# A change to a kernel

A Trainium2 kernel in raw Bass. Each change is traced through the code before it is run; then its result is given, and at the end why.

## The inputs

The reference program's inputs, by name, type and shape:

~~~text
x: float32 [1024, 512]
src: int32 [17408]
dst: int32 [17408]
L0_gnn_weight: float32 [512, 512]
L0_gnn_bias: float32 [512]
L0_ffn_gate_w: float32 [512, 16]
L0_ffn_gate_b: float32 [16]
L0_ffn_w1: float32 [16, 512, 1024]
L0_ffn_b1: float32 [16, 1024]
L0_ffn_w2: float32 [16, 1024, 512]
L0_ffn_b2: float32 [16, 512]
L0_ffn_gamma: float32 [16, 512]
L0_ffn_beta: float32 [16, 512]
L1_gnn_gate_W: float32 [512, 4]
L1_gnn_gate_b: float32 [4]
L1_gnn_Wl: float32 [4, 2, 512, 512]
L1_gnn_bl: float32 [4, 2, 512]
L1_gnn_Wr: float32 [4, 2, 512, 512]
L1_ffn_controller: float32 [512, 16, 4]
L1_ffn_f1: float32 [512, 16, 4, 32]
L1_ffn_f2: float32 [16, 4, 32, 512]
~~~

## The kernel

This version passes the check below. Parts that the changes do not touch are left out, as marked.

~~~python
from contextlib import ExitStack
import concourse.bass as bass
import concourse.mybir as mybir
P = 128
ALU = mybir.AluOpType
ACT = mybir.ActivationFunctionType
AX = mybir.AxisListType
F32 = mybir.dt.float32
F16 = mybir.dt.float16
FR = mybir.dt.float32r
I32 = mybir.dt.int32
N, D = 1024, 512
TT, DC = N // P, D // P
# ... lines 14 to 39 left out
def rsqrt_steps(dve, step, out, var, eps, half, tmp):
    step(dve.tensor_scalar(half, var, eps, None, ALU.add))
    dve.tensor_scalar(tmp.bitcast(I32), half.bitcast(I32), 1, None, ALU.logical_shift_right)
    step(dve.tensor_scalar(half, half, -0.5, None, ALU.mult))
    step(dve.tensor_scalar(out.bitcast(I32), tmp.bitcast(I32), -1.0, float(0x5F3759DF), ALU.mult, ALU.add))
    for _ in range(3):
        if len(out.shape) == 2 and out.shape[1] == 1:
            step(dve.tensor_scalar(tmp, out, out, half, ALU.mult, ALU.mult))
        else:
            step(dve.tensor_tensor(tmp, out, out, ALU.mult))
            step(dve.tensor_tensor(tmp, tmp, half, ALU.mult))
        step(dve.scalar_tensor_tensor(out, tmp, 1.5, out, ALU.add, ALU.mult))
def row_stats(dve, st, t):
    return dve.bn_stats(st.stats[:, t, :], st.x[:, t, :])
def load_x(eng, st, part):
    for t in range(part, TT, 2):
        eng.dma_start(st.x[:, t, :], st.x_dram[t * P:(t + 1) * P, :]).then_inc(st.x_in[t // 2], 16)
def x_stats(dve, step, st, number, first=0, end=TT):
# ... lines 58 to 60 left out
        ins = row_stats(dve, st, t)
    step(ins)
def norm_stats(dve, step, st, first=0, end=TT):
    these = slice(first, end)
    for t in range(first, end):
        ins = dve.bn_aggr(st.mv[:, t, :], st.stats[:, t, :])
    step(ins)
    rsqrt_steps(dve, step, st.rstd[:, these], st.mv[:, these, 1], LN_EPS, st.half[:, these], st.tmp[:, these])
def norm_tile(dve, st, xn, t):
    return dve.tensor_scalar(xn[:, t, :], st.x[:, t, :], st.mv[:, t, 0:1], st.rstd[:, t:t + 1],
                             ALU.subtract, ALU.mult)
# ... lines 72 to 74 left out
        ins = pe.matmul(ps, left(a, i), right(b, i), start=start and u == 0, stop=stop and u == len(terms) - 1, **kw)
# ... lines 76 to 89 left out
class Persistent:
    def __init__(self, kit, ctx, graph_ctx):
# ... lines 92 to 98 left out
        self.half = sb("half", [P, TT])
        self.tmp = sb("tmp", [P, TT])
# ... lines 101 to 111 left out
def turn_tile(pe, ps, st, t, xn_ready, xnT_ready, xnT_turned, there=0):
# ... lines 113 to 117 left out
        ins = pe.transpose(ps[:, t % 2, c * P:(c + 1) * P], st.xn[:, t, c * P:(c + 1) * P], st.ident[:, :])
    ins.then_inc(xnT_turned, 1)
def take_tile(act, ps, st, t, xnT_ready, xnT_turned):
    act.wait_ge(xnT_turned, t + 1)
    act.activation(st.xnT[:, :, t * P:(t + 1) * P], ps[:, t % 2, :].rearrange("p (c m) -> p c m", m=P), ACT.Copy
                   ).then_inc(xnT_ready, 1)
def stage_graph(kit, st, x, src, dst, weight, bias):
    nc = kit.nc
    with ExitStack() as ctx:
# ... lines 127 to 132 left out
            st.xnT = kit.sb(early, "xnT", [P, DC, N])
        h_hl = sb("h_hl", [P, 2, TT, D], FR)
# ... lines 135 to 171 left out
        deg = sb("deg", [P, TT])
        deg_half = sb("deg_half", [P, 2, TT])
        dinv = sb("dinv", [P, TT])
# ... lines 175 to 184 left out
        xn_ready, xnT_turned, xnT_ready = sem("xn_ready"), sem("xnT_turned"), sem("xnT_ready")
        away_ready, lo_ready = sem("away_ready"), sem("lo_ready")
        h_done, h_ready = sem("h_done"), sem("h_ready")
# ... lines 188 to 192 left out
        dinv_ready, high_ready, adj_ready = sem("dinv_ready"), sem("high_ready"), sem("adj_ready")
        over_ready, over_summed, many_ready = sem("over_ready"), sem("over_summed"), sem("many_ready")
        rest_ready, rest_stored = sem("rest_ready"), sem("rest_stored")
        mixed, mixed_free, xn_there = sem("mixed"), sem("mixed_free"), sem("xn_there")
        extra_c = extra_i[:, 0, :, :].rearrange("o k w -> o (k w)")
        extra_w = extra_i[:, 1, :, :].rearrange("o k w -> o (k w)")
        with nc.Block() as block:
            @block.sync
            def _(sp):
# ... lines 202 to 216 left out
                for t in range(TT):
                    sp.wait_ge(mixed_free, t + 1)
# ... lines 219 to 251 left out
            def _(dve):
# ... lines 253 to 264 left out
                for whole, piece, out in ((rows_i, part_i, rows_f), (tail_i, tail_part_i, tail_f)):
                    dve.tensor_scalar(out[:, 0, :], piece[:, 0, :], -1.0, None, ALU.mult)
                    ins = dve.scalar_tensor_tensor(out[:, 1, :], whole[:, 1, :], float(CODE), piece[:, 1, :],
                                                   ALU.mult, ALU.add)
# ... lines 269 to 274 left out
                for b, n in ((0, P), (1, EC - P)):
                    for i in range(2):
                        ins = dve.tensor_scalar(diag[0:n, b, i, 0:n], st.ident[0:n, 0:n], lowhigh[0:n, b, i:i + 1],
                                                None, ALU.mult)
# ... lines 279 to 287 left out
                step(dve.scalar_tensor_tensor(touch[:, :], spans[:, 1, :], limit[0:NW, 0:1], touch[:, :],
                                              ALU.is_ge, ALU.mult))
                step(dve.tensor_tensor(pick[:, :], touch[:, :], iota_f[0:NW, :], ALU.mult))
                step(dve.tensor_reduce(lohi[:, 1:2], pick[:, :], AX.X, ALU.max))
                step(dve.scalar_tensor_tensor(pick[:, :], touch[:, :], -1000.0, iota_f[0:NW, :], ALU.mult, ALU.add))
                step(dve.tensor_reduce(lohi[:, 0:1], pick[:, :], AX.X, ALU.min))
                step(dve.tensor_scalar(lohi[:, 0:1], lohi[:, 0:1], 1000.0, lohi[:, 1:2], ALU.add, ALU.min))
                step(dve.tensor_scalar(lohi[:, 2:3], lohi[:, 1:2], lohi[:, 0:1], 1.0, ALU.subtract, ALU.add))
# ... lines 296 to 314 left out
                step(dve.tensor_scalar(most_f[:, 0:1], most_f[:, 0:1], -2.0, float(NW), ALU.add, ALU.mult))
# ... lines 316 to 325 left out
                with dve.Fori(0, extras) as i:
                    chunk = dve.value_load(extra_c[0:1, bass.ds(i, 1)], min_val=0, max_val=EC)
                    w = dve.value_load(extra_w[0:1, bass.ds(i, 1)], min_val=0, max_val=NW - 1)
                    for k in range(G):
                        dve.wait_ge(slots_free, i * G + (k + 1))
                        dve.tensor_scalar(hot_code[:, k, :], iota_16[:, :], ends[:, 1, bass.ds(chunk + k, 1)],
                                          shift[:, bass.ds(w, 1)], ALU.subtract, ALU.is_equal).then_inc(slots_full, 1)
                    dve.wait_ge(slots_free, i * G + 2 * G)
                    dve.tensor_tensor(exact[:, :, bass.ds(w * WD, WD)], exact[:, :, bass.ds(w * WD, WD)],
                                      ps_c[:, 0, :].rearrange("p (d h) -> p h d", h=TT), ALU.add
                                      ).then_inc(extra_taken, 1)
                def take_window(w):
                    dve.wait_ge(slots_free, extras * G + (w * VISITS + VISITS + G))
                    dve.tensor_tensor(exact[:, :, w * WD:(w + 1) * WD], exact[:, :, w * WD:(w + 1) * WD],
                                      ps_c[:, w % 2, :].rearrange("p (d h) -> p h d", h=TT), ALU.add
                                      ).then_inc(window_taken, 1)
                for w in range(NW):
                    first = dve.value_load(table[0:1, 0, w:w + 1], min_val=0, max_val=EC - 1)
                    if w == 0:
                        dve.wait_ge(extra_taken, extras + 1)
                    for i in range(VISITS):
                        dve.wait_ge(slots_free, extras * G + (w * VISITS + i + 1))
                        dve.tensor_scalar(hot_code[:, i % G, :], iota_16[:, :], ends[:, 1, bass.ds(first + i, 1)],
                                          float(-WN * w), ALU.subtract, ALU.is_equal).then_inc(slots_full, 1)
                    if w >= 1:
# ... lines 351 to 356 stand in the diff
                    step(dve.scalar_tensor_tensor(adj[:, t, :], exact[:, t, :], 0.0, sign[:, t, :],
# ... lines 358 to 372 stand in the diff
                for t in range(TT):
                    dve.wait_ge(mixed, t + 1)
                    dve.scalar_tensor_tensor(st.x[:, t, :], ps_m[:, t % 4, :], dinv[:, t:t + 1], st.x[:, t, :],
                                             ALU.mult, ALU.add).then_inc(mixed_free, 1)
                    dve.wait_ge(mixed_free, t + 1)
                    step(row_stats(dve, st, t))
                    if t == 3:
                        norm_stats(dve, step, st, 0, 4)
                    if t == 4:
                        for u in range(4):
                            ins = norm_tile(dve, st, h, u)
                        ins.then_inc(xn_there, 1)
                    if t == 5:
                        norm_stats(dve, step, st, 4, XN_THERE)
                    if t == 6:
                        for u in range(4, XN_THERE):
# ... lines 389 to 399 left out
                with dve.If(dve.value_load(st.many[0:1, 0:1], min_val=0, max_val=1)):
                    for i in range(2 * TT):
                        s, half = i // 2, slice(i % 2 * 512, (i % 2 + 1) * 512)
# ... lines 403 to 405 left out
                        dve.tensor_tensor(rest[:, i % 2, :], exact[:, s, half], st.countT[:, s, half].bitcast(F32),
                                          ALU.subtract).then_inc(rest_ready, 1)
            @block.tensor
            def _(pe):
# ... lines 410 to 424 left out
                def weigh(m, c):
# ... lines 426 to 428 left out
                    if c == DC - 1:
                        ins.then_inc(h_done, 1)
# ... lines 431 to 440 left out
                pe.nop().then_inc(slots_free, G)
# ... lines 442 to 451 left out
                pe.nop().then_inc(extra_taken, 1)
                with pe.Fori(0, extras) as i:
# ... lines 454 to 456 left out
                    for k in range(G):
                        pe.wait_ge(slots_full, i * G + (k + 1))
                        pe.matmul(ps_c[:, 0, :], low_hot(chunk, k), hot_code[:, k, :], start=k == 0, stop=True,
                                  skip_group_check=True).then_inc(slots_free, 1)
                for w in range(NW):
# ... lines 462 to 467 left out
                        pe.wait_ge(window_taken, w - 1)
                    for i in range(VISITS):
                        pe.wait_ge(slots_full, extras * G + (w * VISITS + i + 1))
                        pe.matmul(ps_c[:, w % 2, :], low_hot(first, i), hot_code[:, i % G, :], start=i == 0, stop=True,
                                  skip_group_check=True).then_inc(slots_free, 1)
                    if w >= 12:
                        pe.wait_ge(h_ready, 1)
                    weigh(1 + w // DC, w % DC)
                    if w >= 11:
                        pe.wait_ge(window_taken, 2 * (w - 11) + 2)
                        turn_count(w - 11)
                for i in range(3 * DC):
                    m = 5 + i // DC
                    pe.wait_ge(h_ready, m - 3)
                    weigh(m, i % DC)
                    if i % 3 == 2 and i < 9:
# ... lines 484 to 501 stand in the diff
                                  ).then_inc(over_summed, 1)
            @block.scalar
            def _(act):
                def low_hots(k):
                    for i in range(LB):
                        c = k * LB + i
                        ins = act.activation(away[:, k % 2, i, :], iota_16[:, 0:P], ACT.Abs, bias=ends[:, 0, c:c + 1])
                    ins.then_inc(away_ready, 1)
                    act.wait_ge(away_ready, k + 1)
                    act.activation(hot_lo[:, k * LB:(k + 1) * LB, :], away[:, k % 2, :, :], ACT.Relu,
                                   bias=1.0, scale=-1.0).then_inc(lo_ready, 1)
                act.wait_ge(rows_ready, 2)
                for k in range(4):
                    low_hots(k)
                for t in range(TT):
                    take_tile(act, ps_t, st, t, xnT_ready, xnT_turned)
                def take_h(m):
                    act.wait_ge(h_done, m + 1)
                    act.activation(h[:, m, :], ps_m[:, m % 4, :], ACT.Copy).then_inc(h_ready, 1)
                def take_sign(t):
                    for half in range(2):
                        act.wait_ge(turned, 2 * t + half + 1)
                        ins = act.activation(sign[:, t, half * 512:(half + 1) * 512], ps_t[:, half, :], ACT.Sign)
                    ins.then_inc(sign_ready, 1)
                    for half in range(2):
                        ins = act.activation(st.count_rows[:, t, half * 512:(half + 1) * 512], ps_t[:, half, :],
                                             ACT.Copy, accum_out=deg_half[:, half, t:t + 1])
                    ins.then_inc(turned_taken, 1)
                for k in range(4, EC // LB):
                    if k == 10:
                        take_h(0)
                    low_hots(k)
                take_h(1)
                take_h(2)
                for t in range(TT):
# ... lines 537 to 548 stand in the diff
XN_THERE = 6
EX, F, TOPK = 16, 1024, 2
FC = F // P
MAXT = N * TOPK // P + EX - 1
LISTS = 32
STEPS = 13
W2Q = 4
class LoopChain:
    def __init__(self, eng, sem, start):
        self.eng, self.sem, self.start, self.n = eng, sem, start, 0
    def __call__(self, ins):
        self.n += 1
        ins.then_inc(self.sem, 1)
        self.eng.wait_ge(self.sem, self.start + self.n)
def stage_moe(kit, st, gate_w, gate_b, w1, b1, w2, b2, gamma, beta):
    nc = kit.nc
    xn_dram, xn_stored = st.xn_dram, st.xn_stored
    with ExitStack() as outer:
# ... lines 567 to 587 left out
        def load_w2(sp, e, half):
            part = slice(half * FC // 2, (half + 1) * FC // 2)
            sp.dma_start(w2_sb[:, part, :], w2[bass.ds(e, 1), half * F // 2:(half + 1) * F // 2, :]
                         .rearrange("e (f p) d -> p (e f) d", p=P)).then_inc(w2_in[half], 16)
        with ExitStack() as ctx:
# ... lines 593 to 603 left out
            before = sb("before", [P, P])
            score = sb("score", [P, TT, EX])
            best = sb("best", [P, TT, 8])
            which = sb("which", [P, TT, 8], mybir.dt.uint32)
# ... lines 608 to 612 left out
            tiles = sb("tiles", [P, EX])
# ... lines 614 to 630 left out
            part = sb("part", [P, 2, TOPK, TT])
# ... lines 632 to 647 left out
            with nc.Block() as block:
# ... lines 649 to 679 left out
                def _(dve):
# ... lines 681 to 688 left out
                    step(dve.tensor_scalar(limit[:, :], iota[:, 0:TT], float(P), None, ALU.mult))
                    step(dve.memset(limit[:, 0:1], -1.0))
                    for q in range(2):
                        half = slice(q * TT // 2, (q + 1) * TT // 2)
# ... lines 693 to 701 left out
                    dve.tensor_tensor(gap[:, :], best[:, :, 1], best[:, :, 0], ALU.subtract).then_inc(route_steps, 1)
# ... lines 703 to 714 left out
                    step(dve.tensor_tensor(ratio[:, :], gap[:, :], ratio[:, :], ALU.mult))
                    for k, share in enumerate((gap, ratio)):
                        ins = dve.tensor_tensor(gates[:, k, :, :], hot[:, k, :, :],
                                                share[:, :].unsqueeze(2).broadcast_to([P, TT, EX]), ALU.mult)
# ... lines 719 to 733 left out
                    step(dve.tensor_reduce(tiles[:, :], above[:, :, :], AX.X, ALU.add))
                    step(dve.tensor_tensor_scan(upto[:, :], st.ones[:, 0:EX], tiles[:, :], 0.0, ALU.mult, ALU.add))
                    step(dve.tensor_tensor(start[:, :], upto[:, :], tiles[:, :], ALU.subtract))
                    dve.tensor_copy(table[0:1, 0, :], tiles[0:1, :])
                    dve.tensor_copy(table[0:1, 1, :], start[0:1, :])
                    step(dve.scalar_tensor_tensor(rank[:, :, :], start[:, :].unsqueeze(1).broadcast_to([P, TT, EX]),
                                                  float(P), rank[:, :, :], ALU.mult, ALU.add))
                    for k in range(TOPK):
                        ins = dve.tensor_tensor(hot[:, k, :, :], hot[:, k, :, :], rank[:, :, :], ALU.mult)
# ... lines 743 to 747 left out
                    step(dve.tensor_copy(part[:, :, :, :], part_i[:, :, :, :]))
                    step(dve.tensor_tensor(own_tile[:, :, :, :].rearrange("p k t l -> p (k t) l"),
                                           iota[:, 0:LISTS].unsqueeze(1).broadcast_to([P, TOPK * TT, LISTS]),
                                           part[:, 1, :, :].rearrange("p k t -> p (k t)").unsqueeze(2)
                                           .broadcast_to([P, TOPK * TT, LISTS]), ALU.is_equal))
                    for k in range(TOPK):
                        dve.tensor_tensor(hot_tile[:, k, :, :], own_tile[:, k, :, :],
                                          node[:, :].unsqueeze(2).broadcast_to([P, TT, LISTS]), ALU.mult)
                        dve.tensor_tensor(hot_row[:, k, :, :], iota[:, :].unsqueeze(1).broadcast_to([P, TT, P]),
                                          part[:, 0, k, :].unsqueeze(2).broadcast_to([P, TT, P]), ALU.is_equal
# ... lines 758 to 769 left out
                    step(dve.tensor_scalar(spare[:, :], listed_f[:, :], 0.0, lane[:, 0:1], ALU.is_equal, ALU.mult))
# ... lines 771 to 808 left out
                def _(act):
                    for q in range(2):
# ... lines 811 to 813 left out
                        act.activation(scoreT[:, q * 512:(q + 1) * 512], ps_q[:, q, :], ACT.Copy
# ... lines 815 to 817 left out
        with ExitStack() as ctx:
# ... lines 819 to 841 left out
            h_done, h_taken, h_high, hT_ready = sem("h_done3"), sem("h_taken"), sem("h_high"), sem("hT_ready")
# ... lines 843 to 845 left out
            def expert(eng, pair, b, of_first=None):
# ... lines 847 to 851 left out
                tiles = eng.value_load(table[0:1, 0, bass.ds(e, 1)], min_val=1, max_val=TT)
                return e, tiles, before
# ... lines 854 to 859 left out
            def quarter(i):
                return slice(i * FC // W2Q, (i + 1) * FC // W2Q)
            with nc.Block() as block:
                @block.sync
                def _(sp):
# ... lines 865 to 869 left out
                    with sp.Fori(0, EX // 2 - 1) as pair:
                        this = None
                        for b in range(2):
                            this = e, tiles, before = expert(sp, pair, b, this)
                            sp.wait_ge(w2_ready, (e + 1) * W2Q + W2Q // 2)
                            load_w2(sp, e + 2, 0)
                            sp.wait_ge(h_done, (before + tiles) * 2)
# ... lines 877 to 879 left out
                            sp.wait_ge(y_taken, before + tiles + 1)
                            sp.wait_ge(copied, affine_before(before + tiles))
# ... lines 882 to 886 left out
                def _(pool):
# ... lines 888 to 914 left out
                    with pool.Fori(0, EX // 2) as pair:
                        this = None
                        for b in range(2):
                            this = _, tiles, before = expert(pool, pair, b, this)
                            with pool.Fori(0, tiles) as j:
# ... lines 920 to 935 left out
                def _(pe):
# ... lines 937 to 942 left out
                    with pe.Fori(0, EX // 2) as pair:
                        this = None
                        for b in range(2):
                            this = _, tiles, before = expert(pe, pair, b, this)
                            with pe.Fori(0, tiles) as j:
# ... lines 948 to 950 left out
                                for f in range(FC):
# ... lines 952 to 956 left out
                                    if f % 4 == 3:
                                        ins.then_inc(h_done, 1)
# ... lines 959 to 968 left out
                def _(act):
                    def take_rows(g):
                        act.wait_ge(rows_turned, g + 1)
                        act.activation(shares[:, bass.ds(g * EX, EX)], rows[:, D:D + EX], ACT.Copy
                                       ).then_inc(copied, 1)
                        act.activation(rowsT[:, :, :], ps_x[:, :, :], ACT.Copy).then_inc(rowsT_ready, 1)
                    def split_w2(number, b, half):
                        act.wait_ge(w2_in[half], number * 16)
                        for i in range(half * W2Q // 2, (half + 1) * W2Q // 2):
                            act.activation(w2_hl[:, b, 0, quarter(i), :], w2_sb[:, quarter(i), :], ACT.Copy
                                           ).then_inc(w2_high, 1)
                    act.nop().then_inc(h_taken, 2)
# ... lines 981 to 983 left out
                    with act.Fori(0, EX // 2) as pair:
                        this = None
                        for b in range(2):
                            this = e, tiles, before = expert(act, pair, b, this)
                            with act.Fori(0, tiles) as j:
                                g = (before + j).with_bounds(min_val=0, max_val=MAXT - 1)
                                is_first = act.value_load(first[0:1, bass.ds(g, 1)], min_val=0, max_val=1)
                                for half in range(2):
                                    act.wait_ge(h_done, g * 2 + (half + 1))
# ... lines 993 to 998 left out
                                    act.activation(hT_hl[:, 0, half * 4:half * 4 + 4, :], hT[:, half * 4:half * 4 + 4, :],
                                                   ACT.Copy).then_inc(h_high, 1)
# ... lines 1001 to 1006 left out
                                act.activation(share[:, :], shares[:, bass.ds(g * EX + e, 1)], ACT.Copy
                                               ).then_inc(copied, 1)
                                act.wait_ge(affine_in[b], (pair + 1) * 48)
                                act.activation(held[:, 0, :], affine[:, b, 1, :], ACT.Copy)
                                act.wait_ge(copied, own_share(g))
                                act.activation(held[:, 1, :], affine[:, b, 2, :], ACT.Copy, scale=share[:, 0:1]
# ... lines 1013 to 1017 left out
                def _(dve):
                    def split_w2(number, b, half):
                        for i in range(half * W2Q // 2, (half + 1) * W2Q // 2):
                            dve.wait_ge(w2_high, number * W2Q + (i + 1 - W2Q))
                            dve.tensor_tensor(w2_hl[:, b, 1, quarter(i), :], w2_sb[:, quarter(i), :],
                                              w2_hl[:, b, 0, quarter(i), :].bitcast(F32), ALU.subtract
                                              ).then_inc(w2_ready, 1)
                    def root_of(step):
                        rsqrt_steps(dve, step, rs[:, 0:1], mean[:, 1:2], LN_EPS, rs[:, 1:2], rs[:, 2:3])
                    def rows_out(step, following):
                        dve.wait_ge(copied, affine_before(following))
                        step(dve.tensor_tensor(rs[:, 1:2], rs[:, 0:1], share[:, :], ALU.mult))
                        step(dve.scalar_tensor_tensor(y_norm[:, :], y[:, :], mean[:, 0:1], held[:, 0, :],
                                                      ALU.subtract, ALU.mult))
                        dve.wait_ge(y_moved, (following + 1) * 16)
                        dve.scalar_tensor_tensor(y_out[:, :], y_norm[:, :], rs[:, 1:2], held[:, 1, :],
                                                 ALU.mult, ALU.add).then_inc(y_ready, 1)
# ... lines 1035 to 1040 left out
                    dve.nop().then_inc(y_taken, 1)
                    dve.nop().then_inc(y_done, 1)
                    dve.nop().then_inc(y_ready, 1)
                    with dve.Fori(0, EX // 2) as pair:
                        this = None
                        for b in range(2):
                            this = e, tiles, before = expert(dve, pair, b, this)
                            with dve.Fori(0, tiles) as j:
# ... lines 1049 to 1052 left out
                                for half in range(2):
                                    dve.wait_ge(h_high, g * 2 + (half + 1))
                                    part = slice(half * 4, half * 4 + 4)
                                    dve.tensor_tensor(hT_hl[:, 1, part, :], hT[:, part, :],
                                                      hT_hl[:, 0, part, :].bitcast(F32), ALU.subtract
# ... lines 1058 to 1076 left out
GX, LAYERS = 4, 2
PICKS = 32
LEAST = 3
HW = D + 2
def sum_rows(pe, ps, st, rows, t, many, rest, rest_in, rest_used, number, ready, sources):
    for s in sources:
        if ready is not None:
            pe.wait_ge(ready, s + 1)
        if s == TT - 1:
            with pe.If(many):
                pe.wait_ge(rest_in, number * 16)
                for r in range(TT):
                    for part in range(2):
                        ins = pe.matmul(ps, rest[:, r, :], rows[:, part, r, :], start=False, stop=False,
                                        skip_group_check=True)
                ins.then_inc(rest_used, 1)
        for part in range(2):
            ins = pe.matmul(ps, st.countT[:, s, t * P:(t + 1) * P], rows[:, part, s, :],
                            start=s == 0 and part == 0, stop=s == TT - 1 and part == 1, skip_group_check=True)
    return ins
def load_rest(pool, st, rest, rest_in, rest_used, tiles, steps):
    many = pool.value_load(st.many[0:1, 0:1], min_val=0, max_val=1)
    with pool.If(many):
        with pool.Fori(0, steps) as step:
            with pool.Fori(0, tiles) as t:
                pool.wait_ge(rest_used, step * tiles + t + 1)
                pool.dma_start(rest[:, :, :].bitcast(F32), st.rest_dram[:, :, bass.ds(t * P, P)]).then_inc(rest_in, 16)
                pool.wait_ge(rest_in, (step * tiles + t + 1) * 16)
class Layers:
    def __init__(self, kit, ctx):
# ... lines 1107 to 1109 left out
        self.scale = sb("scale5", [P, TT, GX, 2])
        self.hot = sb("hot5", [P, TOPK, TT, GX])
        self.w1 = sb("w1_hl5", [P, 2, 2 * DC, D], FR)
        self.xnT = sb("xnT5", [P, 2, DC, N], FR)
# ... lines 1114 to 1120 left out
        self.which = sb("which5", [P, TT, 8], mybir.dt.uint32)
# ... lines 1122 to 1129 left out
def split_high(act, st, ly, hl, k):
    act.wait_ge(ly.w_in, (k + 1) * 16)
    act.activation(hl[:, 0, k % 2 * DC:(k % 2 + 1) * DC, :], st.x[:, 0:DC, :], ACT.Copy).then_inc(ly.w_high, 1)
def split_low(dve, st, ly, hl, k):
    part = slice(k % 2 * DC, (k % 2 + 1) * DC)
    dve.wait_ge(ly.w_high, k + 1)
    dve.tensor_tensor(hl[:, 1, part, :], st.x[:, 0:DC, :], hl[:, 0, part, :].bitcast(F32), ALU.subtract
# ... lines 1137 to 1142 left out
def sage_inputs(kit, st, ly, gate_w, gate_b, wl, wr):
    nc = kit.nc
    xnT, meanT = ly.xnT, ly.meanT
    inv, prob, peak, iota_i = ly.inv, ly.prob, ly.peak, ly.iota_i
    with ExitStack() as ctx:
# ... lines 1148 to 1162 left out
        xn_ready, high_ready, low_ready = sem("xn_ready5"), sem("high_ready5"), sem("low_ready5")
# ... lines 1164 to 1174 left out
        with nc.Block() as block:
# ... lines 1176 to 1188 left out
            def _(dve):
                step = kit.dve_chain.on(dve)
                for first in (0, TT // 2):
# ... lines 1192 to 1195 left out
                    for t in range(first, first + TT // 2):
                        dve.wait_ge(high_ready, t + 1)
                        dve.tensor_tensor(xn_hl[:, 1, t, :], xn[:, t, :], xn_hl[:, 0, t, :].bitcast(F32),
                                          ALU.subtract).then_inc(low_ready, 1)
                dve.wait_ge(gate_copied, GW_HIGH)
                dve.tensor_tensor(gw_hl[:, :, 1, :], gw[:, :, :], gw_hl[:, :, 0, :].bitcast(F32), ALU.subtract
# ... lines 1202 to 1204 left out
                step(dve.scalar_tensor_tensor(inv[:, :], st.deg_in[:, :], 0.0, inv[:, :], ALU.is_gt, ALU.mult))
                def average(t):
# ... lines 1207 to 1209 left out
                    dve.tensor_scalar(mean[:, t % 2, :], ps_a[:, t % 2, :], inv[:, t:t + 1], None, ALU.mult
                                      ).then_inc(mean_ready, 1)
                def low(out, i, t):
                    dve.wait_ge(turned_high, i + 1)
                    dve.tensor_tensor(out[:, 1, :, t * P:(t + 1) * P], ps_t[:, i % 2, :, :],
                                      out[:, 0, :, t * P:(t + 1) * P].bitcast(F32), ALU.subtract
                                      ).then_inc(turned_low, 1)
                def softmax():
# ... lines 1218 to 1222 left out
                    dve.tensor_tensor(prob[:, :, 0:GX], prob[:, :, 0:GX],
                                      peak[:, :].unsqueeze(2).broadcast_to([P, TT, GX]), ALU.subtract
# ... lines 1225 to 1241 left out
            def _(pe):
# ... lines 1243 to 1248 left out
                def score(q):
                    pe.wait_ge(turned_low, XN(q * 4 + 3) + 1)
                    for c in range(DC):
                        pe.matmul(ps_q[:, q, :], gw_hl[:, c, :, :], xnT[:, 0, c, q * 512:(q + 1) * 512],
                                  start=c == 0, stop=False, skip_group_check=True)
                    for c in range(DC):
                        ins = pe.matmul(ps_q[0:GX, q, :], gw_hl[:, c, 0, :], xnT[:, 1, c, q * 512:(q + 1) * 512],
                                        start=False, stop=c == DC - 1, skip_group_check=True)
# ... lines 1257 to 1267 left out
                pe.nop().then_inc(rest_used, 1)
# ... lines 1269 to 1296 left out
            def _(act):
                for t in range(TT):
                    act.wait_ge(xn_ready, t + 1)
                    act.activation(xn_hl[:, 0, t, :], xn[:, t, :], ACT.Copy).then_inc(high_ready, 1)
                act.wait_ge(loaded, 32)
                act.activation(gw_hl[:, :, 0, :], gw[:, :, :], ACT.Copy).then_inc(gate_copied, 1)
                def high(out, i, t):
                    act.wait_ge(turned, i + 1)
                    act.activation(out[:, 0, :, t * P:(t + 1) * P], ps_t[:, i % 2, :, :], ACT.Copy
                                   ).then_inc(turned_high, 1)
                for t in range(TT):
# ... lines 1308 to 1310 left out
                    if t in (3, 4):
                        act.wait_ge(scored, SCORED_T[t - 3])
                        act.activation(scoreT[:, (t - 3) * 512:(t - 2) * 512], ps_q[:, t - 3, :], ACT.Copy
# ... lines 1314 to 1322 left out
def choose(dve, step, ly):
    inv, prob, peak, best, which = ly.inv, ly.prob, ly.peak, ly.best, ly.which
# ... lines 1325 to 1327 left out
    step(dve.tensor_tensor(prob[:, :, 0:GX], prob[:, :, 0:GX],
                           peak[:, :].unsqueeze(2).broadcast_to([P, TT, GX]), ALU.mult))
    for t in range(TT):
        ins = dve.max(best[:, t, :], prob[:, t, :])
    step(ins)
    for t in range(TT):
        ins = dve.max_index(which[:, t, :], best[:, t, :], prob[:, t, :])
# ... lines 1335 to 1338 left out
        ins = dve.tensor_tensor(ly.hot[:, k, :, :], iota[:, :].unsqueeze(1).broadcast_to([P, TT, GX]),
                                which_f[:, :, k].unsqueeze(2).broadcast_to([P, TT, GX]), ALU.is_equal)
    step(ins)
    step(dve.tensor_tensor(chosen[:, :, :], ly.hot[:, 0, :, :], ly.hot[:, 1, :, :], ALU.add))
    dve.tensor_tensor(ly.scale[:, :, :, 1], chosen[:, :, :], prob[:, :, 0:GX], ALU.mult)
    step(dve.tensor_copy(ly.scale[:, :, :, 0], inv[:, :].unsqueeze(2).broadcast_to([P, TT, GX])))
def sage_layers(kit, st, ly, wl, bl, wr):
    nc = kit.nc
    w1, xnT, meanT = ly.w1, ly.xnT, ly.meanT
    rows_of = lambda part, s: st.countT[:, s, part * D:(part + 1) * D]
    count_rows, mean, z = st.x[:, DC:DC + 2, :].rearrange("p a d -> p (a d)"), st.x[:, DC + 2, :], st.x[:, DC + 3, :]
    with ExitStack() as ctx:
# ... lines 1351 to 1377 left out
        part = sb("part5", [P, 2, TOPK, TT])
# ... lines 1379 to 1403 left out
        def extent(eng, e):
            tiles = eng.value_load(table[0:1, 0, e:e + 1], min_val=LEAST, max_val=TT)
            first = eng.value_load(table[0:1, 1, e:e + 1], min_val=0, max_val=PICKS - LEAST)
            return tiles, first
        def over_tiles(eng, e, body):
            tiles, first = extent(eng, e)
            for j in range(LEAST - 1):
                body(first + j, j)
            with eng.Fori(LEAST - 1, tiles) as j:
                body((first + j).with_bounds(min_val=0, max_val=PICKS - 1), None)
            return tiles, first
        with nc.Block() as block:
            @block.sync
            def _(sp):
# ... lines 1418 to 1437 left out
                tiles, first = extent(sp, GX - 1)
                sp.wait_ge(z_moved, (first + tiles + 1) * 16)
                load_x(sp, st, 0)
            @block.gpsimd
            def _(pool):
# ... lines 1443 to 1461 left out
                for e in range(GX):
# ... lines 1463 to 1491 left out
                    pool.nop().then_inc(index_set, 1)
                    over_tiles(pool, e, tile)
                tiles, first = extent(pool, GX - 1)
                pool.wait_ge(h_in, (first + tiles + GX) * 16)
                pool.wait_ge(a_in, (first + tiles + 2) * 16)
                pool.wait_ge(z_moved, (first + tiles + 1) * 16)
                last = (first + tiles - 1).with_bounds(min_val=0, max_val=PICKS - 1)
                pool.tensor_copy(index_a[:, :], gathered[:, bass.ds(last, 1)])
            @block.scalar
            def _(act):
                act.nop().then_inc(mean_ready, 1)
                act.nop().then_inc(z_ready, 1)
                for e in range(GX):
                    for t in range(TT):
# ... lines 1506 to 1509 left out
                        act.activation(rows_of(0, t), h32[:, u % 2, 0:D], ACT.Copy).then_inc(f_high, 1)
                        if t in (2, 5):
                            split_high(act, st, ly, w2, 4 * e + 2 + t // 4)
                        if e == 0 and t == 6:
                            act.wait_ge(turned, 1)
                            act.activation(aT[:, 0, :, :].rearrange("p s m -> p (s m)"),
                                           ps_a[:, :, :].rearrange("p a m -> p (a m)"), ACT.Copy
# ... lines 1517 to 1519 left out
                    def tile(g, j):
                        act.wait_ge(turned, g * 3 + 2)
                        act.activation(hT[:, 0, :, :].rearrange("p c m -> p (c m)"), ps_h[:, :], ACT.Copy
                                       ).then_inc(turned_high, 1)
                        act.wait_ge(summed, g + 1)
                        act.activation(mean, ps_g[:, :], ACT.Copy, scale=h_rows[:, D:D + 1]).then_inc(mean_ready, 1)
                        act.wait_ge(z_ready, g + 1)
                        act.activation(gate[:, :], h_rows[:, D + 1:HW], ACT.Copy).then_inc(gate_ready, 1)
                        act.wait_ge(turned, g * 3 + 3)
                        act.activation(mT[:, 0, :, :].rearrange("p c m -> p (c m)"), ps_m[:, :], ACT.Copy
                                       ).then_inc(turned_high, 1)
                        act.wait_ge(turned, g * 3 + 4)
                        act.activation(aT[:, 0, :, :].rearrange("p s m -> p (s m)"),
                                       ps_a[:, :, :].rearrange("p a m -> p (a m)"), ACT.Copy).then_inc(turned_high, 1)
# ... lines 1534 to 1536 left out
                        act.activation(z, z, ACT.Relu, scale=gate[:, 0:1]).then_inc(z_ready, 1)
                    if e < GX - 1:
                        split_high(act, st, ly, w1, 4 * e + 4)
                    tiles, first = over_tiles(act, e, tile)
                act.wait_ge(z_moved, (first + tiles + 1) * 16)
                load_x(act, st, 1)
            @block.vector
            def _(dve):
# ... lines 1545 to 1551 left out
                def place_slots():
# ... lines 1553 to 1563 left out
                    step(dve.tensor_tensor_scan(upto[:, :], st.ones[:, 0:GX], tiles_of[:, :], 0.0, ALU.mult, ALU.add))
                    step(dve.tensor_tensor(start[:, :], upto[:, :], tiles_of[:, :], ALU.subtract))
                    dve.tensor_copy(table[0:1, 0, :], tiles_of[0:1, :])
                    dve.tensor_copy(table[0:1, 1, :], start[0:1, :])
                    step(dve.scalar_tensor_tensor(rank[:, :, :], start[:, :].unsqueeze(1).broadcast_to([P, TT, GX]),
                                                  float(P), rank[:, :, :], ALU.mult, ALU.add))
# ... lines 1570 to 1577 left out
                def mark_slots(k):
                    for t in range(TT):
                        dve.tensor_scalar(hot_row[:, k, t, :], iota[:, :], part[:, 0, k, t:t + 1], None, ALU.is_equal)
                        dve.tensor_scalar(hot_tile[:, k, t, :], iota[:, 0:PICKS], part[:, 1, k, t:t + 1],
                                          node[:, t:t + 1], ALU.is_equal, ALU.mult).then_inc(hots_ready, 1)
# ... lines 1583 to 1592 left out
                dve.nop().then_inc(f_biased, 2)
                dve.nop().then_inc(z_biased, 1)
                choose(dve, step, ly)
                count_slots()
                for e in range(GX):
                    for t in range(TT):
# ... lines 1599 to 1612 left out
                        if e == 0:
# ... lines 1614 to 1619 left out
                            if t == 6:
                                dve.wait_ge(turned_high, 1)
                                dve.tensor_tensor(aT[:, 1, :, :].rearrange("p s m -> p (s m)"),
                                                  ps_a[:, :, :].rearrange("p a m -> p (a m)"),
                                                  aT[:, 0, :, :].rearrange("p s m -> p (s m)").bitcast(F32),
                                                  ALU.subtract).then_inc(turned_low, 1)
# ... lines 1626 to 1650 left out
            def _(pe):
# ... lines 1652 to 1669 left out
                for e in range(GX):
# ... lines 1671 to 1696 left out
                    def tile(g, j):
# ... lines 1698 to 1729 left out
                        def weigh(left, base, cs, start, stop):
                            return product(pe, ps_z[:, :], lambda a, i: left[:, a, cs[i], :],
                                           lambda a, i: w2[:, a, base + cs[i], :], len(cs), start, stop,
                                           skip_group_check=True)
# ... lines 1734 to 1758 left out
def stage_sets(kit, st, controller, f1, f2, out):
    nc = kit.nc
    with ExitStack() as ctx:
# ... lines 1762 to 1797 left out
        xn_ready, xnT_turned, xnT_ready = sem("xn_ready6"), sem("xnT_turned6"), sem("xnT_ready6")
        high_ready, low_ready = sem("high_ready6"), sem("low_ready6")
# ... lines 1800 to 1807 left out
        with nc.Block() as block:
# ... lines 1809 to 1839 left out
            def _(dve):
# ... lines 1841 to 1854 left out
                def low(t):
                    dve.wait_ge(high_ready, t + 1)
# ... lines 1857 to 1875 left out
                def take_mask(q):
                    tiles = slice(q * TT // 2, (q + 1) * TT // 2)
# ... lines 1878 to 1925 left out
            def _(pe):
# ... lines 1927 to 1968 left out
                for q in range(QC):
# ... lines 1970 to 1972 left out
                    for j in range(2):
                        s = 4 * q + 2 * j
                        for c in range(DC):
                            ins = pe.matmul(ps_o[2 * j * SF:2 * (j + 1) * SF, q // QB % 2, at:at + 2 * NG],
                                            f1_sb[:, c, s * SF:(s + 2) * SF], takenT[:, c, :, s:s + 2],
                                            start=c == 0, stop=c == DC - 1, tile_position=(0, 2 * j * SF),
                                            skip_group_check=True)
# ... lines 1980 to 2006 left out
            def _(act):
                for first in (0, TT // 2):
                    for t in range(first, first + TT // 2):
                        take_tile(act, ps_t, st, t, xnT_ready, xnT_turned)
                    for t in range(first, first + TT // 2):
                        act.activation(xn_hl[:, 0, t, :], st.xn[:, t, :], ACT.Copy).then_inc(high_ready, 1)
                for t in range(TT):
                    for c in range(DC):
                        u = t * DC + c
                        act.wait_ge(taken_done, u + 1)
                        act.activation(takenT[:, c, t * GT:(t + 1) * GT, :],
                                       ps_w[:, u % 4, :].rearrange("p (g s) -> p g s", s=SE),
                                       ACT.Copy).then_inc(taken_ready, 1)
# ... lines 2020 to 2029 left out
                for i in range(TT * QQ):
# ... lines 2031 to 2034 left out
                    act.activation(z_hl[:, 0, t % 2, q, :], ps_w[:, q, :], ACT.Copy).then_inc(z_high, 1)
# ... lines 2036 to 2061 left out
~~~

## The check

Each version is built for the chip and then run in the instruction-level simulator with its race detector on. The run must end, and the outputs must be finite and agree with the reference within bounds. A version can fail by a data race, a semaphore race, a deadlock, NaN or inf, wrong values, a read of memory that it has not written, or a refusal by the build. The simulator fills memory that was never written with NaN and refuses most reads of bytes that still belong to an earlier tile.

## Change 1, to the kernel above

~~~diff
--- before.py
+++ after.py
@@ -351,6 +351,9 @@
                         take_window(w - 1)
                 take_window(NW - 1)
                 dve.wait_ge(window_taken, NW)
+                def root_of_degrees(tiles):
+                    rsqrt_steps(dve, step, dinv[:, tiles], deg[:, tiles], 1.0, st.half[:, tiles], st.tmp[:, tiles])
+                    dve.nop().then_inc(dinv_ready, 1)
                 for t in range(TT):
                     own_block = adj[:, t, t * P:(t + 1) * P]
                     dve.wait_ge(sign_ready, t + 1)
@@ -358,15 +361,18 @@
                                                   ALU.is_gt, ALU.max, accum_out=deg[:, t:t + 1]))
                     dve.tensor_tensor(own_block, own_block.bitcast(F32), st.ident[:, :], ALU.add
                                       ).then_inc(adj_there, 1)
+                    if t == TT // 2 - 1:
+                        root_of_degrees(slice(0, TT // 2))
                 dve.wait_ge(adj_there, TT)
-                rsqrt_steps(dve, step, dinv[:, :], deg[:, :], 1.0, st.half[:, :], st.tmp[:, :])
-                dve.nop().then_inc(dinv_ready, 1)
-                dve.wait_ge(h_ready, TT)
-                for t in range(TT):
-                    dve.wait_ge(high_ready, t + 1)
-                    dve.scalar_tensor_tensor(h_hl[:, 1, t, :], h[:, t, :], dinv[:, t:t + 1],
-                                             h_hl[:, 0, t, :].bitcast(F32), ALU.mult, ALU.subtract
-                                             ).then_inc(adj_ready, 1)
+                for q in range(2):
+                    if q == 1:
+                        root_of_degrees(slice(TT // 2, TT))
+                        dve.wait_ge(h_ready, TT)
+                    for t in range(q * TT // 2, (q + 1) * TT // 2):
+                        dve.wait_ge(high_ready, t + 1)
+                        dve.scalar_tensor_tensor(h_hl[:, 1, t, :], h[:, t, :], dinv[:, t:t + 1],
+                                                 h_hl[:, 0, t, :].bitcast(F32), ALU.mult, ALU.subtract
+                                                 ).then_inc(adj_ready, 1)
                 for t in range(TT):
                     ins = dve.tensor_tensor(st.x[:, t, :], st.x[:, t, :], bias_bc[:, :], ALU.add)
                 step(ins)
@@ -484,18 +490,26 @@
                         t = 5 + i // 3
                         pe.wait_ge(window_taken, 2 * t + 2)
                         turn_count(t)
-                for t in range(TT):
-                    if t >= 4:
-                        pe.wait_ge(mixed_free, t - 3)
-                    else:
-                        pe.wait_ge(h_ready, 5 + t)
-                    for s in range(TT):
+                def mix(t, q):
+                    for s in range(q * TT // 2, (q + 1) * TT // 2):
                         if t == 0:
                             pe.wait_ge(adj_ready, s + 1)
                         for part in range(2):
                             ins = pe.matmul(ps_m[:, t % 4, :], adj[:, s, t * P:(t + 1) * P], h_hl[:, part, s, :],
-                                            start=s == 0 and part == 0, stop=s == TT - 1 and part == 1)
-                    ins.then_inc(mixed, 1)
+                                            start=s == 0 and part == 0, stop=s == TT - 1 and part == 1,
+                                            skip_group_check=True)
+                    return ins
+                for t in range(2):
+                    pe.wait_ge(h_ready, 5 + t)
+                    mix(t, 0)
+                for t in range(TT):
+                    if t >= 4:
+                        pe.wait_ge(mixed_free, t - 3)
+                    elif t >= 2:
+                        pe.wait_ge(h_ready, 5 + t)
+                    if t >= 2:
+                        mix(t, 0)
+                    mix(t, 1).then_inc(mixed, 1)
                     if t == 2:
                         pe.wait_ge(over_ready, 1)
                         pe.matmul(ps_c[:, 0, 0:1], st.ones[:, :], over_max[:, :], start=True, stop=True
@@ -537,12 +551,15 @@
                     take_sign(t)
                     if t in (0, 4, 5, 6):
                         take_h(max(3, t))
-                take_h(TT - 1)
-                act.wait_ge(dinv_ready, 1)
-                act.wait_ge(h_ready, TT)
-                for t in range(TT):
-                    act.activation(h_hl[:, 0, t, :], h[:, t, :], ACT.Copy, scale=dinv[:, t:t + 1]
-                                   ).then_inc(high_ready, 1)
+                for q in range(2):
+                    if q == 1:
+                        take_h(TT - 1)
+                        act.wait_ge(h_ready, TT)
+                    act.wait_ge(dinv_ready, q + 1)
+                    act.wait_ge(h_ready, (q + 1) * TT // 2)
+                    for t in range(q * TT // 2, (q + 1) * TT // 2):
+                        act.activation(h_hl[:, 0, t, :], h[:, t, :], ACT.Copy, scale=dinv[:, t:t + 1]
+                                       ).then_inc(high_ready, 1)
                 act.wait_ge(count_stored, TT * 16)
                 for s in range(TT):
                     act.activation(st.countT[:, s, :], exact[:, s, :], ACT.Copy).then_inc(countT_ready, 1)
~~~

### Trace

1. Hunks in order.
   - DVE `root_of_degrees(tiles)`: `dinv`, `deg`, `st.half` and `st.tmp` by column slice, `dinv_ready` +1 per call.
   - DVE adjacency loop: calls it at t = 3 for columns 0:4. The second call and the `h_ready >= TT` wait move to q = 1 of a split low-part loop (`h_hl[:, 1, t, :]`, `adj_ready`).
   - PE: `mix(t, q)` halves the sum over s. Banks 0 and 1 of `ps_m` are opened early, and `skip_group_check=True` is added.
   - ACT: the high parts `h_hl[:, 0, t, :]` are split. Tiles 0 to 3 now precede `take_h(TT - 1)`, with waits `dinv_ready >= q + 1` and `h_ready >= 4` or `8`.

2. Is `deg[:, 0:4]` complete at the first root? Each `accum_out=deg[:, t:t + 1]` instruction is inside `step(...)`, which waits for its completion. At t = 3, columns 0 to 3 are written. The slice has shape [128, 4], so the two `tensor_tensor` steps are taken rather than the one-column form. The last step of the root is waited for before `dve.nop().then_inc(dinv_ready, 1)`, so the nop does not signal early. The second root writes columns 4:8 while ACT may read `dinv[:, t:t + 1]` for t = 0..3, which are different bytes. This closes.

3. Can the waits form a cycle?
   - After the sign loop, ACT has issued `take_h` for 0..6, so `h_ready` reaches 7 without further work.
   - At q = 0 it needs `dinv_ready` 1. DVE gives that after `sign_ready` 4, already issued by ACT.
   - ACT writes high 0..3, then `take_h(7)` waits `h_done` 8. That comes from the weigh loop, which stands before any `mix` on PE.
   - DVE at q = 0 waits only on `high_ready` 1..4. At q = 1 it raises `dinv_ready` to 2 before it waits `h_ready` 8.
   - PE `mix(0, 0)` waits `h_ready` 5 and `adj_ready` 1..4; `mix(0, 1)` waits `adj_ready` 5..8.
   No cycle appears in these lines.

4. Does the split accumulation keep its sums? The order is `mix(0,0)`, `mix(1,0)`, `mix(0,1)`, `mix(1,1)`, then both halves for each t >= 2. `start` is true only at s = 0, part 0; `stop` only at s = 7, part 1. Each `ps_m[:, t % 4, :]` slice holds 512 fp32 values, a full 2 KiB bank. The Trainium skill's PSUM page says that a first matmul clears bits only in its own bank, on the quadrants written, so opening bank 1 leaves bank 0's bits set. `mix(0,1)` therefore adds.

5. Are banks 0 and 1 free by then? Bank 0 last held h tile 4 and bank 1 tile 5. `pe.wait_ge(h_ready, 5 + t)` gives 5 and 6, after those copies. Banks 2 and 3 are taken at `h_ready` 7 and 8, so `take_h(7)` reading bank 3 does not meet `mix(0, 0)`. From t = 4 on, `mixed_free >= t - 3` stands ahead of both halves. `adj` is covered too: every `adj_ready` increment follows `dve.wait_ge(adj_there, TT)` on DVE.

6. Does the low part read `h` before it is written? At q = 0 DVE has no `h_ready` wait of its own. `high_ready >= t + 1` comes from ACT after its `h_ready >= 4`, so h tiles 0..3 have landed. The RAW dependency on `h` closes transitively.

7. What else did the removed ordering protect? Before, neither engine wrote `h_hl` until `h_ready` was 8, which implies `h_done` 8: every weigh matmul had finished reading its operands. Now tiles 0..3 of both parts are written without it. Does `h_hl` share bytes with a weigh operand?
   - `st.xnT = kit.sb(early, "xnT", [P, DC, N])` is indented inside an inner block and allocated on a stack named `early`. The very next line, `h_hl = sb("h_hl", [P, 2, TT, D], FR)`, is dedented.
   - That is the shape of a scope closed at once so that `h_hl` takes over its bytes. The opening of the block is left out, so this is inferred from name and indentation.
   - `xnT` is 4 * 1024 * 4 = 16384 bytes per partition; `h_hl` is 32768.

8. Under that layout, which accesses meet? The body of `weigh(m, c)` is left out; its arguments indicate chunk c of `xnT` for node tile m. One chunk is 4096 bytes, and one `h_hl` tile of one part is 2048. If `xnT` starts the region, `h_hl[:, 0, 0:4]` covers chunks 0 and 1. If a 16 KiB `xn` precedes it, `h_hl[:, 1, 0:4]`, written by DVE, covers the same chunks. Tile 3 covers chunk 1, nodes 512..1023, which includes node tile 7.

9. Is `weigh(7, 1)` ordered before either write of tile 3?
   - In the PE loop, i = 8 is `weigh(7, 0)`, followed by `turn_count(7)` since 8 % 3 == 2; i = 9, 10, 11 are `weigh(7, 1)`, `(7, 2)` and `(7, 3)`.
   - ACT passes `take_sign(7)` on `turned` 16, so only `weigh(7, 0)` is known finished. The last `h_done` ACT has seen is 7, from `take_h(6)`.
   - Its q = 0 waits are `dinv_ready` 1 and `h_ready` 4. Neither covers i = 9.
   - DVE's q = 0 low part follows `high_ready`, with the same knowledge.
   So `weigh(7, 1)` and the write of tile 3 have no edge between them. `act.wait_ge(h_ready, TT)` and `dve.wait_ge(h_ready, TT)` come only at q = 1.

10. Remaining places: operand kinds are unchanged from the removed lines, and `mixed` still rises once per t, on the last matmul of the tile. `high_ready` and `adj_ready` still total 8. Nothing further fails there.

11. Weighing: waits, counts and PSUM sums hold. The exposed point is the early write of `h_hl` tiles 0..3 over what appears to be `xnT`'s freed space while the last weigh matmuls may still read it. If the overlay is as the indentation suggests, the race detector should report an unordered read and write on SBUF. The doubt is the hidden allocation lines; with separate buffers the version would pass. The forecast is a data race.

Verdict before the run: it fails with a data race (chance of passing: 33 in 100).

### Result

The version failed with a data race.

~~~text
RaceCondition: Single-core race (core 0)
WRITE(h_hl) without proper synchronization with prior op READ(xnT) which is PE instruction #299, but this WRITE is only synchronized with PE instructions through #298.
Prior Instruction I-5024 :  PE Matmult wait:S[xnT_ready]>=8 out=[dt.float32@ps_m_set+1536:[[2048, 128], [1, 512]]] in=[dt.float32@wgt_set+512:[[2048, 128], [1, 512]], dt.float32@xnT_set+1920:[[4096, 128], [1, 128]]] start_tensor_calc=False stop_tensor_calc=False tile_size=(128, 128) tile_position=(0, 0) 
Current Instruction I-2270 : DVE TensorScalarPtr wait:S[high_ready]>=4 out=[dt.float32r@h_hl_set+5632:[[8192, 128], [1, 512]]] in=[dt.float32@h_set+1536:[[4096, 128], [1, 512]], dt.float32@dinv_set+3:[[8, 128], [1, 1]], dt.float32@h_hl_set+1536:[[8192, 128], [1, 512]]] op0=AluOpType.mult reverse0=False op1=AluOpType.subtract reverse1=False apply_transpose=False is_tensor_scalar_addr=False is_scalar_tensor_tensor=True is_tensor_tensor_scan=False negate_second_output=False  update:S[adj_ready]++1
~~~

## Trying a fix

Step 9 found it. The unsynchronized read, PE #299 at xnT_set+1920, is weigh(7, 1): 1024 + 7 * 128. The DVE write at h_hl_set+5632 is low tile 3: 4096 + 3 * 512. DVE is ordered only through #298, so tile 3 needs h_done 8.

~~~diff
--- before.py
+++ after.py
@@ -370,4 +370,6 @@
                         dve.wait_ge(h_ready, TT)
                     for t in range(q * TT // 2, (q + 1) * TT // 2):
+                        if t == TT // 2 - 1:
+                            dve.wait_ge(h_done, TT)
                         dve.wait_ge(high_ready, t + 1)
                         dve.scalar_tensor_tensor(h_hl[:, 1, t, :], h[:, t, :], dinv[:, t:t + 1],
~~~

h_done reaches 8 on the last matmul of weigh(7, 3), after weigh(7, 1), so the write of low tile 3 gains its edge. Tiles 0 to 2 meet only reads through weigh(7, 0). PE reaches weigh(7, 3) before any mix, so the wait closes no visible cycle. The high parts likely lie over the older xn. A fault in left-out lines, hidden behind this race, is the remaining risk. Chance of passing: 88 in 100.

The patched version passed the check.

The passing run confirms that the wait on `h_done` 8 orders low tile 3 behind `weigh(7, 1)`, and that no further fault showed; the patched version was not run on a chip. The patch cures the race. It orders a little more than the race needs, since `weigh(7, 2)` and `weigh(7, 3)` are waited for too. That low tiles 0 to 2 and the high parts need no wait was inferred from a layout in left-out lines.

## Why change 1 failed

Bytes reused from a closed scope may be written only after the old tenant's last reads. In the passing kernel `dve.wait_ge(h_ready, TT)` ordered every weigh matmul before any low part; the change moved it to q = 1. The count 8 of `h_done`, given at `c == DC - 1` of m = 7, covers them all, since the Trainium skill's TensorE page says matmuls complete in order. A chip could be harmed too: its overview page says engines are independent processors, so DVE could overwrite the operand first (not run).

The trace in hindsight. The trace's forecast of a data race was right, and step 9 decided it. No extra wait on ACT was needed for the patched version to pass.

Steps 7 and 8 rested on a left-out scope, inferred from `early` and indentation. The message shows that the two buffers overlap, and its pair fits the second placement of step 8, a 16 KiB buffer ahead of `xnT`, with DVE as the writer. Under that placement ACT's high tiles 0 to 3 miss `xnT`. The body of `weigh` was also unseen, and the matmul in the message fits the reading given there.

To carry over. When a wait on a full count is split so that half the work starts earlier, check whether the early writes land in bytes reused from a closed scope, and whether that wait was also what held them behind another engine's last reads.
